# A change to a kernel

A Trainium2 kernel in raw Bass. Each change is traced through the code before it is run; then its result is given, and at the end why.

## The inputs

From the reference program:

~~~python
kernel_name = 'mk_flamingo_gated_d4_seqx_r8_8a6472'
~~~

The reference program's inputs, by name, type and shape:

~~~text
x: float32 [4, 512, 128]
ctx_1024: float32 [4, 77, 128]
mask_BxSxS2_bk0: bool [4, 512, 77]
mask_Bx1x1xS2_bf1: bool [4, 1, 1, 77]
g_xattn: float32 [4]
g_ffn: float32 [4]
L0_xattn_Wq: float32 [128, 128]
L0_xattn_bq: float32 [128]
L0_xattn_Wk: float32 [128, 128]
L0_xattn_bk: float32 [128]
L0_xattn_Wv: float32 [128, 128]
L0_xattn_bv: float32 [128]
L0_xattn_Wo: float32 [128, 128]
L0_xattn_bo: float32 [128]
L0_ffn_router_w: float32 [128, 8]
L0_ffn_router_b: float32 [8]
L0_ffn_expert_w: float32 [8, 128, 128]
L0_ffn_expert_b: float32 [8, 128]
L1_xattn_Wq: float32 [128, 128]
L1_xattn_Wk: float32 [128, 128]
L1_xattn_Wv: float32 [128, 128]
L1_xattn_gq: float32 [128]
L1_xattn_bq: float32 [128]
L1_xattn_gk: float32 [128]
L1_xattn_bk: float32 [128]
L1_xattn_gv: float32 [128]
L1_xattn_bv: float32 [128]
L1_ffn_gate_w: float32 [8, 128]
L1_ffn_wg: float32 [8, 512, 128]
L1_ffn_bg: float32 [8, 512]
L1_ffn_wi: float32 [8, 512, 128]
L1_ffn_bi: float32 [8, 512]
L1_ffn_wo: float32 [8, 128, 512]
L1_ffn_bo: float32 [8, 128]
L2_xattn_Wq: float32 [128, 1024]
L2_xattn_bq: float32 [1024]
L2_xattn_Wk: float32 [128, 1024]
L2_xattn_bk: float32 [1024]
L2_xattn_Wv: float32 [128, 1024]
L2_xattn_bv: float32 [1024]
L2_xattn_Wo: float32 [1024, 128]
L2_xattn_bo: float32 [128]
L2_ffn_g1: float32 [128]
L2_ffn_Wq: float32 [128, 128]
L2_ffn_Wdkv: float32 [128, 64]
L2_ffn_Wuk: float32 [64, 128]
L2_ffn_Wuv: float32 [64, 128]
L2_ffn_Wo: float32 [128, 128]
L2_ffn_g2: float32 [128]
L2_ffn_gate_w: float32 [128, 8]
L2_ffn_w1: float32 [8, 128, 256]
L2_ffn_w2: float32 [8, 256, 128]
L3_xattn_w_q: float32 [128, 128]
L3_xattn_b_q: float32 [128]
L3_xattn_w_k: float32 [128, 128]
L3_xattn_b_k: float32 [128]
L3_xattn_w_v: float32 [128, 128]
L3_xattn_b_v: float32 [128]
L3_xattn_w_o: float32 [128, 128]
L3_xattn_b_o: float32 [128]
L3_ffn_Wp1: float32 [128, 128]
L3_ffn_bp1: float32 [128]
L3_ffn_Wp2: float32 [128, 8]
L3_ffn_bp2: float32 [8]
L3_ffn_W1: float32 [8, 128, 256]
L3_ffn_b1: float32 [8, 256]
L3_ffn_W2: float32 [8, 256, 128]
L3_ffn_b2: float32 [8, 128]
L3_ffn_Wo: float32 [128, 128]
L3_ffn_bo: float32 [128]
~~~

## The kernel

This version passes the check below. Parts that the changes do not touch are left out, as marked.

~~~python
import numpy as np
import concourse.bass as bass
from concourse import mybir
from contextlib import ExitStack
F32 = mybir.dt.float32
BF16 = mybir.dt.bfloat16
F16 = mybir.dt.float16
I32 = mybir.dt.int32
U8 = mybir.dt.uint8
ALU = mybir.AluOpType
ACT = mybir.ActivationFunctionType
AX = mybir.AxisListType
B, S, D = 4, 512, 128
KEYS = 77
H, HD = 16, 8
HD2 = 64
P = 128
TB = S // P
NT = B * TB
HK = H * KEYS
CK = B * KEYS
NC = -(-HK // P)
LAST = HK - (NC - 1) * P
E = 8
HID1 = 512
HID2 = 256
J1, J2 = HID1 // P, HID2 // P
# ... lines 28 to 31 left out
BANK = 512
# ... lines 33 to 39 stand in the diff
TURNED = {X0: 1, F0: 1, X1: 2, F1: 1, X2: 1, MLA: 1, MOE: 1, X3: 1, F3: 1}
def before(table, s, kv):
# ... lines 42 to 48 stand in the diff
KV_SB0 = {X0: 0, X2: 2, X3: 2 + H}
FOLD = {X0: 0, X1: 1, X3: 2}
# ... lines 51 to 57 stand in the diff
        self.k = k
        self.n = k if g is None else g * u + k
        self.group = k // TB if g is None else (g + k // TB if u == TB else None)
    def slot(self, m):
# ... lines 62 to 78 left out
class Chain:
    def __init__(self, eng, sem, base=0):
        self.eng, self.sem, self.base, self.k = eng, sem, base, 0
    def link(self, ins):
        self.k += 1
        ins.then_inc(self.sem, 1)
        self.eng.wait_ge(self.sem, self.base + self.k)
GROUPS = {
# ... lines 87 to 93 stand in the diff
          ("wp1", D), ("bp1", 1), ("wp2", E), ("bp2", E), ("3fwo", D), ("3fbo", D)],
# ... lines 95 to 98 left out
for _g, _items in GROUPS.items():
    _start = _at
    for _n, _w in _items:
        PLACE[_n] = (_at, _w)
# ... lines 103 to 109 stand in the diff
            return ctx.enter_context(nc.sbuf_tensor(name, shape, dt))
        def sem(name):
            return ctx.enter_context(nc.semaphore(name))
        W = sb("W", [P, PACKED])
        def w(name, rows=P):
            a, n = PLACE[name]
            return W[0:rows, a:a + n]
        x = sb("x", [P, NT, D])
        FT = sb("FT", [P, B * S])
# ... lines 119 to 123 left out
        KBD = sb("KBD", [P, B, HK])
        VW = sb("VW", [P, B, NC, D])
        VBD = sb("VBD", [P, HK])
# ... lines 127 to 136 stand in the diff
        tg = sb("tg", [P, 8])
        stats = sb("stats", [P, NT, 6])
# ... lines 139 to 148 left out
        rec = sb("rec", [P, TB])
# ... lines 150 to 156 stand in the diff
        att_flat = att[:, :, :].rearrange("p a n -> p (a n)")
        wT_s = att_flat[0:E, 2 * HK:2 * HK + B * S].rearrange("e (i p) -> e i p", p=P)
        wT_c = PT[0:E, 0, 0:TB, :]
        G = att[:, :, :].rearrange("p a n -> p (a n)")[:, 0:12 * NT * E].rearrange("p (k t e) -> p k t e", k=12, e=E)
        xn_at = (xn_s, PT[:, 1, 4:8, :])
# ... lines 162 to 168 left out
        vT2 = att[:, 2:4, :].rearrange("p a n -> p (a n)").rearrange("p (c n) -> p c n", n=CK)
        VWT = U[:, 4096:4096 + B * HK].rearrange("p (b n) -> p b n", b=B)
# ... lines 171 to 180 stand in the diff
        mneg = C[:, 0:NT * KEYS].rearrange("p (t k) -> p t k", k=KEYS)
# ... lines 182 to 194 left out
        sg = att_flat[:, R0:R0 + 2 * S].rearrange("p (a n) -> p a n", a=2)
# ... lines 196 to 206 stand in the diff
        s_stats, s_aggr, s_ve, s_rstd, s_xn = map(sem, ("stats_done", "aggregated", "var_eps", "rstd_done", "normed"))
        turned, turned_sb = sem("turned"), sem("turned_copied")
        x_new = sem("x_new")
        gate_chain, exp_gate = sem("gate_chain"), sem("exp_gate")
        router_ps = sem("router_ps")
        w_ready, wT_ps, wT_sb, wb_ps = sem("w_ready"), sem("wT_ps"), sem("wT_sb"), sem("wb_ps")
# ... lines 213 to 216 left out
        kbd, vbd, vw_ps, vw_sb, vw_bo = map(sem, ("kbd_done", "vbd_done", "vw_ps", "vw_sb", "vw_bo"))
# ... lines 218 to 226 left out
        v_chain, v_split = sem("v_chain"), sem("v_split")
        mla_ps, v_ps, mla_sb = sem("mla_ps"), sem("v_ps"), sem("mla_sb")
        e0_staged, e0_ps, e0_read, e0_summed = map(sem, ("e0_staged", "e0_ps", "e0_read", "e0_summed"))
        up_ps, silu, gated, down_ps = map(sem, ("up_ps", "silu", "gated", "down_ps"))
# ... lines 231 to 237 stand in the diff
        def tiles_before(s):
# ... lines 239 to 247 left out
        def tok(b, i, n=1):
            return bass.ds(b * TB + i, n)
        def cols(b, n=S):
            return bass.ds(b * n, n)
# ... lines 252 to 270 left out
        def _(sp):
            for sm, n in CREDITS:
                sp.sem_inc(sm, n)
            def load(dst, src, g):
                sp.dma_start(dst, src).then_inc(ld[g], 16)
# ... lines 276 to 278 left out
            for g in "bcde":
                a, z = WIDTH[g]
                load(W[:, a:z], packed[:, a:z], g)
# ... lines 282 to 290 stand in the diff
            sp.wait_ge(x_new, XNEW0[MLA])
            load(U[:, 4096:4096 + E * SEL], w_ffn3, "f3")
            for b in range(B):
                sp.wait_ge(x_new, XNEW0[F3] + b + 1)
# ... lines 295 to 298 left out
        def _(pe):
# ... lines 300 to 306 left out
            def turn(nth, rounds, rows=P, s=None, b=0):
                pe.wait_ge(s_xn, TB * rounds)
                two = s is not None and turn_bank(s, 1) != 7
# ... lines 310 to 317 stand in the diff
                first = B if s == MLA else 0
                ahead = 1 if turn_bank(s, 1) != 7 else 0
                if s in WARM:
                    pe.wait_ge(turned_sb, TURN0[s] + 1)
# ... lines 322 to 337 left out
            def weighted_bias(n, rows):
                pe.wait_ge(w_ready, n + 1)
                for b in range(B):
                    for i in range(TB):
                        t = pe.transpose(ps[0:E, 2 + b, i * P:(i + 1) * P], w_all[:, b * TB + i, :], ident)
                    t.then_inc(wT_ps, 1)
                for b in range(B):
                    pe.wait_ge(wT_sb, n * B + b + 1)
                    for i in range(TB):
                        t = mm(ps[:, 2 + b, i * D:(i + 1) * D], wT_s[:, b * TB + i, :], rows, start=True, stop=True)
                    t.then_inc(wb_ps, 1)
# ... lines 349 to 410 left out
            def cross(s):
# ... lines 412 to 457 left out
                else:
                    pe.wait_ge(vw_sb, FOLD[s] * B + 3)
                if s == X2:
                    pe.wait_ge(bf_done, 3)
# ... lines 462 to 515 stand in the diff
                mm(ps[:, 6, :], w("0wq"), xnT_s[:, :], start=True, stop=True).then_inc(q_ps, 1)
# ... lines 517 to 538 left out
            for b in range(B):
# ... lines 540 to 547 stand in the diff
            pe.wait_ge(ld["d"], 16)
            def latents(b):
                turned_copied(MLA, b)
                mm(ps[:, 6, :], w("mwq"), xnT_s[:, :], start=True, stop=True).then_inc(mla_ps, 1)
# ... lines 552 to 589 left out
            def weigh(t):
                n = t.n
                b, h = batch_and_head(t)
                pe.wait_ge(m_summed, n + 1)
                for c, (i, j) in enumerate(BLOCKS):
                    if c % 4 == 0:
                        pe.wait_ge(m_probsT, n * 3 + c // 4 + 4)
                    for half in range(2):
                        q = mm(ps[:, 7, i * PIECES * VE:(i + 1) * PIECES * VE], PH[:, t.slot(2), half, c, :],
                               values_of(b, j, h), start=(j == 0 and half == 0), stop=(j == i and half == 1))
                q.then_inc(m_attn, 1)
# ... lines 601 to 606 left out
            for b in range(B):
# ... lines 608 to 610 left out
                           start=True, stop=True)
# ... lines 612 to 618 stand in the diff
                if b >= 3:
                    pe.wait_ge(roped, b - 2)
                mm(ps[:, 3 + b % 3, :], w("rot"), FT[:, b * S:(b + 1) * S], start=True, stop=True).then_inc(rot_ps, 1)
# ... lines 622 to 659 left out
        def _(act):
# ... lines 661 to 739 left out
            def gate_exp(n, chain, src, dst):
                act.wait_ge(gate_chain, chain)
                go(dst, src, ACT.Exp).then_inc(exp_gate, 1)
            def copy_wT(n):
                for b in range(B):
# ... lines 745 to 766 stand in the diff
                act.wait_ge(q_ps, b + 1)
                go(FT[:, cols(b)], ps[:, 6, :], ACT.Identity, bias=w("0b")[:, 0:1]).then_inc(q_sb, 1)
# ... lines 769 to 787 left out
            act.wait_ge(turned_sb, TURN0[X1] + 2 * B + 1)
            cross(X1, 1.0)
            starts(act, F1)
# ... lines 791 to 798 stand in the diff
            act.wait_ge(turned_sb, TURN0[X2] + B + 1)
            cross(X2, HD2 ** -0.5)
            starts(act, MLA)
            act.wait_ge(ld["d"], 16)
# ... lines 803 to 834 left out
            for b in range(B):
# ... lines 836 to 838 left out
                go(oT_s[b % 2][:, :], ps[:, b, :], ACT.Copy).then_inc(ot_sb, 1)
            starts(act, MOE)
# ... lines 841 to 847 stand in the diff
                act.wait_ge(q_ps, b + 2 * B + 1)
                go(FT[:, cols(b)], ps[:, 6, :], ACT.Identity, bias=w("3b")[:, 0:1]).then_inc(q_sb, 1)
# ... lines 850 to 864 left out
            def result3(t):
                act.wait_ge(r3_ps, t.n + 1)
                wait(act, o3_ps, t.n)
                go(r_s[:, :, :].rearrange("p i d -> p (i d)"), ps[:, 2, :], ACT.Identity,
                   bias=sel[:, t.slot(2), SEL - 1:SEL]).then_inc(r3_sb, 1)
            skewed_loop(act, [(gelu3, 0), (result3, 1)], B, 2)
        @block.gpsimd
# ... lines 872 to 877 stand in the diff
                at = slice(b * TB, (b + 1) * TB)
                tt(out[:, at], var[:, at], minus_half[:, :], ALU.pow).then_inc(s_rstd, 1)
# ... lines 880 to 908 left out
            pool.wait_ge(ld["m1"], 16)
            pool.tensor_scalar(C[:, 0:NT * KEYS], mask_u8[:, :], 1.0e9, -1.0e9, ALU.mult, ALU.add).then_inc(mneg_set, 1)
            roots(F0)
            values_and_roots(X1)
# ... lines 913 to 918 stand in the diff
            roots(MLA)
# ... lines 920 to 942 left out
        def _(dve):
# ... lines 944 to 961 left out
            def normed(n, n_turn, src, dst, b, rms=None, rows=P):
                dve.wait_ge(s_rstd, n + 1)
                if n_turn is not None:
                    wait(dve, turned, n_turn)
                for i in range(TB):
                    k = b * TB + i
                    if rms is not None:
                        ts(dst(i), src(i), rms[0:rows, k:k + 1], None, ALU.mult).then_inc(s_xn, 1)
                    else:
                        ts(dst(i), src(i), mv[0:rows, k, 0:1], rstd[0:rows, k:k + 1], ALU.subtract, ALU.mult)\
                            .then_inc(s_xn, 1)
            def xn_of(nth, rows=P):
                return lambda i: xn_at[nth % 2][0:rows, i, :]
            def rows_of(t, b):
                return lambda i: t[:, b * TB + i, :]
            def moments_of_x(s, first=0):
                for b in range(first, B):
                    moments(ROUND0[s] + b, rows_of(x, b), b)
# ... lines 980 to 986 stand in the diff
            def row(t, b, i):
                return t[:, tok(b, i), :].rearrange("p t d -> p (t d)")
            def block_keys(s):
                starts(dve, s)
                dst = KBD[:, :, :].rearrange("p b (h k) -> p b h k", k=KEYS)
# ... lines 992 to 1045 left out
                def update(t):
                    dve.wait_ge(attn_out, t.n + n0 + 3)
                    xt = x[:, bass.ds(t.n, 1), :].rearrange("p t d -> p (t d)")
                    stt(xt, ps[:, 6 + t.slot(2), 0:D], tg[:, LAYER[s]:LAYER[s] + 1], xt, ALU.mult, ALU.add)\
                        .then_inc(x_new, 1)
# ... lines 1051 to 1058 left out
            def gate(s, n, base, tanh):
# ... lines 1060 to 1100 left out
                if tanh is not None:
# ... lines 1102 to 1109 stand in the diff
                for b in range(B):
# ... lines 1111 to 1153 stand in the diff
            norm_x(X0)
# ... lines 1155 to 1196 left out
            cross(X1)
# ... lines 1198 to 1205 stand in the diff
            for u in range(1, 3 * H, 2):
# ... lines 1207 to 1267 left out
            for b in range(B):
# ... lines 1269 to 1271 left out
                if b >= 1:
                    dve.wait_ge(x_new, XNEW0[MLA] + b)
                    moments(ROUND0[MOE] + b - 1, rows_of(y, b - 1), b - 1, rms=b + 2)
            starts(dve, MOE)
# ... lines 1276 to 1282 stand in the diff
            dve.wait_ge(ld["rope"], 16)
            dve.wait_ge(kv_ps, KV_PS0[X3] + 3)
# ... lines 1285 to 1355 left out
def _pack(i):
    f = np.float32
    ident = np.eye(P, dtype=f)
# ... lines 1359 to 1365 left out
    v = {
        "ident": ident,
        "hm": (np.arange(P)[:, None] // HD == np.arange(H)[None, :]).astype(f),
        "desc": np.tile(np.arange(E, 0, -1, dtype=f), (P, 1)),
# ... lines 1370 to 1375 left out
        "0eb": _pad(i["L0_ffn_expert_b"]), "0rw": i["L0_ffn_router_w"], "0rb": _rows(i["L0_ffn_router_b"]),
# ... lines 1377 to 1382 stand in the diff
        "mwq": i["L2_ffn_Wq"], "mwd": i["L2_ffn_Wdkv"], "mwuk": _pad(i["L2_ffn_Wuk"]), "mwuv": _pad(i["L2_ffn_Wuv"]),
# ... lines 1384 to 1394 left out
    return np.ascontiguousarray(np.concatenate([v[n] for n in order], 1))
# ... lines 1396 to 1401 left out
def kernel(**inputs):
# ... lines 1403 to 1405 left out
    def up(a):
        return a.transpose(2, 0, 1).reshape(D, -1)
    def down(a):
        e, h, d = a.shape
        return a.reshape(e, h // P, P, d).transpose(2, 0, 1, 3).reshape(P, -1)
    def cols_of(a):
        e, h = a.shape
        return a.reshape(e, h // P, P).transpose(2, 0, 1)
# ... lines 1414 to 1421 stand in the diff
                               2).reshape(P, -1),
# ... lines 1423 to 1427 left out
    nc = _bacc.Bacc("TRN2", target_bir_lowering=False, num_devices=1)
# ... lines 1429 to 1435 stand in the diff
~~~

## The check

Each version is built for the chip and then run in the instruction-level simulator with its race detector on. The run must end, and the outputs must be finite and agree with the reference within bounds. A version can fail by a data race, a semaphore race, a deadlock, NaN or inf, wrong values, a read of memory that it has not written, or a refusal by the build. The simulator fills memory that was never written with NaN and refuses most reads of bytes that still belong to an earlier tile.

## Change 1, to the kernel above

~~~diff
--- before.py
+++ after.py
@@ -33,7 +33,15 @@
 NEG = -3.0e38
 SEL = HID2 + J2 + J2 * D + 1
 TOP1, TOP2, TOP2N = 8, 19, 18
+RANKS = 21
 LN_EPS, RMS_EPS = 1e-5, 1e-6
+K2 = 2
+SLOTS = NT * P * K2 // P + E - 1
+EXPERT = 2 * HID1 + 2 * J1 + HID1
+GATED = 2 * HID1 + 2 * J1
+LOADS = 13
+MAGIC = 12582912.0
+RING = 4
 X0, F0, X1, F1, X2, MLA, MOE, X3, F3 = range(9)
 KV1 = 2
 ROUNDS = {X0: 1, F0: 1, X1: 2, F1: 1, X2: 1, MLA: 2, MOE: 1, X3: 1, F3: 1}
@@ -42,7 +50,7 @@
     return sum(B * table[i] for i in range(s)) + (kv if s > X1 else 0)
 ROUND0 = {s: before(ROUNDS, s, KV1) + (KV1 if s == X1 else 0) for s in range(9)}
 TURN0 = {s: before(TURNED, s, KV1) + (KV1 if s == X1 else 0) for s in range(9)}
-X_NEW = {X0: NT, F0: B + NT, X1: NT, F1: B + NT * E, X2: NT, MLA: B, MOE: NT * E, X3: B + NT, F3: B}
+X_NEW = {X0: NT, F0: B + NT, X1: NT, F1: 2 * B, X2: NT, MLA: B, MOE: NT * E, X3: B + NT, F3: B}
 XNEW0 = {s: 2 + sum(X_NEW[i] for i in range(s)) for s in range(10)}
 LAYER = {X0: 0, X1: 1, X2: 2, X3: 3}
 KV_PS0 = {X0: 0, X1: 2, X2: 3, X3: 3 + H}
@@ -51,7 +59,7 @@
 WARM = {F1: 10, MLA: 18, MOE: 10, F3: 10}
 WARM_FOLD = 4
 EARLY = 3
-UNIT0 = {F1: 0, MOE: B * E * J1}
+UNIT0 = 2
 BLOCKS = [(i, j) for i in range(TB) for j in range(i + 1)]
 class Tile:
     def __init__(self, g, u, k):
@@ -87,7 +95,8 @@
     "a": [("ident", P), ("hm", H), ("desc", E), ("gates", 8), ("ctxT", CK),
           ("0wq", D), ("0wk", D), ("0wv", D), ("0wo", D), ("0b", 3), ("0bo", D)],
     "b": [("0we", E * D), ("0eb", D), ("0rw", E), ("0rb", E),
-          ("1wq", D), ("1wkv", 2 * D), ("1gb", 6), ("1gw", E), ("1bo", D)],
+          ("1wq", D), ("1wkv", 2 * D), ("1gb", 6), ("1gw", E), ("1bo", D), ("below", P), ("lane", P), ("step", NT), ("tile", SLOTS),
+          ("token", NT), ("spare", 1), ("again", E * NT), ("one", 1)],
     "c": [("2wqT", 8 * D), ("2wk", 8 * D), ("2wv", 8 * D), ("2wo", 8 * D), ("2b", 24), ("2bo", D), ("2cm", KEYS)],
     "d": [("mwq", D), ("mwd", LAT), ("mwuk", D), ("mwuv", D), ("mwo", D), ("mg", 2), ("mgw", E), ("mcm", P)],
     "e": [("3wq", D), ("3wk", D), ("3wv", D), ("3wo", D), ("3b", 3), ("3bo", D), ("rot", P),
@@ -103,7 +112,7 @@
         _at += _w
     WIDTH[_g] = (_start, _at)
 PACKED = _at
-def build(nc, x_in, packed, w_ffn1, w_moe, w_ffn3, rope, mask1, mask3, out):
+def build(nc, x_in, packed, w_ffn1, w_moe, w_ffn3, rope, mask1, mask3, normed1, sums1, out):
     ctx = ExitStack()
     with ctx:
         def sb(name, shape, dt=F32):
@@ -127,10 +136,9 @@
         att = sb("att", [P, 4, HK])
         PT = sb("PT", [P, 2, NC, P])
         C = sb("C", [P, B * HK])
-        U = sb("U", [P, 3 * E * HID1])
+        U = sb("U", [P, E * EXPERT])
         mask_u8 = sb("mask_u8", [P, NT * KEYS], U8)
         mask3_u8 = sb("mask3_u8", [P, CK], U8)
-        bo3 = sb("bo3", [P, D])
         identb = sb("identb", [P, P], BF16)
         cmaskb = sb("cmaskb", [P, HK], BF16)
         diagb = sb("diagb", [P, P], BF16)
@@ -150,7 +158,6 @@
         o_sum = sb("o_sum", [P, TB, VE])
         w_all = sb("w_all", [P, NT, E])
         w_c = sb("w_c", [P, TB, E])
-        G3 = sb("G3", [P, 6, B, E])
         hp_s = sb("hp_s", [P, B])
         chosen = sb("chosen", [P, B], I32)
         r_s = PT[:, 0, 0:TB, :]
@@ -171,10 +178,28 @@
         y = U[:, 9100:9100 + NT * D].rearrange("p (t d) -> p t d", d=D)
         cosT = U[:, 11264:11264 + S]
         sinT = U[:, 11264 + S:11264 + 2 * S]
-        WG1 = U[:, 0:E * HID1].rearrange("p (e n) -> p e n", e=E)
-        WI1 = U[:, E * HID1:2 * E * HID1].rearrange("p (e n) -> p e n", e=E)
-        WO1 = U[:, 2 * E * HID1:3 * E * HID1].rearrange("p (e j d) -> p e j d", e=E, d=D)
-        bgi = sb("bgi", [P, 2, E, J1])
+        W1E = U[:, :].rearrange("p (e n) -> p e n", e=E)
+        KBD_flat = KBD[:, :, :].rearrange("p b n -> p (b n)")
+        VW_flat = VW[:, :, :, :].rearrange("p b c n -> p (b c n)")
+        xn1 = KBD_flat[:, 0:NT * D].rearrange("p (t d) -> p t d", d=D)
+        picked = KBD_flat[:, NT * D:NT * D + RING * D].rearrange("p (r d) -> p r d", d=D)
+        pickedT = KBD_flat[:, NT * D + RING * D:NT * D + (RING + 2) * D].rearrange("p (r d) -> p r d", d=D)
+        result = KBD_flat[:, NT * D + (RING + 2) * D:NT * D + (2 * RING + 2) * D].rearrange("p (r d) -> p r d", d=D)
+        lanes = C[:, 0:K2 * NT * P].rearrange("p (n l) -> p n l", l=P)
+        entries = VW_flat[:, 0:K2 * NT * 3 * SLOTS].rearrange("p (n q j) -> p n q j", n=K2 * NT, q=3)
+        back = (KBD_flat[:, 0:NT * D].rearrange("p (t d) -> p t d", d=D),
+                VW_flat[:, 0:NT * D].rearrange("p (t d) -> p t d", d=D))
+        sg1 = FT[:, 0:2 * HID1].rearrange("p (a n) -> p a n", a=2)
+        hh1 = FT[:, 2 * HID1:4 * HID1].rearrange("p (a n) -> p a n", a=2)
+        chosen1 = att[:, :, :].rearrange("p a n -> p (a n)")[:, 12 * NT * E:12 * NT * E + 2 * EXPERT]\
+            .rearrange("p (a n) -> p a n", a=2)
+        zeros = C[:, B * HK - D:B * HK]
+        fits = VBD[:, 0:E * NT].rearrange("p (e t) -> p e t", e=E)
+        ranks = VBD[:, E * NT:2 * E * NT].rearrange("p (e t) -> p e t", e=E)
+        rk = VBD[:, 2 * E * NT:2 * E * NT + 7 * K2 * NT].rearrange("p (k n) -> p k n", k=7)
+        counts = VBD[:, 512:512 + 4 * E].rearrange("p (k e) -> p k e", k=4)
+        plan = VBD[:, 544:544 + 3 * SLOTS].rearrange("p (q j) -> p q j", q=3)
+        src_row, dst_row, owner = (VBD[:, 704 + k * SLOTS:704 + (k + 1) * SLOTS].bitcast(I32) for k in range(3))
         W1M = U[:, 0:E * HID2].rearrange("p (e n) -> p e n", e=E)
         W2M = U[:, E * HID2:2 * E * HID2].rearrange("p (e j d) -> p e j d", e=E, d=D)
         W3F = U[:, 4096:4096 + E * SEL].rearrange("p (e n) -> p e n", e=E)
@@ -196,11 +221,13 @@
         hh = att_flat[:, R0 + 2 * S:R0 + 4 * S].rearrange("p (a n) -> p a n", a=2)
         sel = att[:, 0:2, 0:SEL]
         hh3 = att_flat[:, 2 * HK:2 * HK + 2 * J2 * S].rearrange("p (a f n) -> p a f n", a=2, f=J2)
+        bo3 = att_flat[:, 2 * HK + 2 * J2 * S + 6 * B * E:2 * HK + 2 * J2 * S + 6 * B * E + D]
+        G3 = att_flat[:, 2 * HK + 2 * J2 * S:2 * HK + 2 * J2 * S + 6 * B * E].rearrange("p (k b e) -> p k b e", k=6, e=E)
         wide = PT[:, :, 0:E, :]
         hsum = PT[:, :, E, :]
         ps = ctx.enter_context(nc.psum_tensor("ps", [P, 8, BANK], F32))
         flat = ps[:, :, :].rearrange("p b n -> p (b n)")
-        ld = {g: sem(f"loaded_{g}") for g in list(GROUPS) + ["x", "f1", "bgi", "moe", "f3", "rope", "m1", "m3"]}
+        ld = {g: sem(f"loaded_{g}") for g in list(GROUPS) + ["x", "f1", "moe", "f3", "rope", "m1", "m3", "sums"]}
         consts = sem("consts")
         tanh_done = sem("tanh_done")
         bf_done = sem("bf_done")
@@ -231,7 +258,16 @@
         pol, pol_sb, sel_done, sel_chain = sem("pol"), sem("pol_sb"), sem("sel_done"), sem("sel_chain")
         h3_ps, h3_sb, r3_ps, r3_sb, o3_ps = map(sem, ("h3_ps", "h3_sb", "r3_ps", "r3_sb", "o3_ps"))
         stored, scratch_w = sem("stored"), sem("w_staged")
-        CREDITS = [(turned, 1), (turned_sb, 1), (vw_ps, 2), (vw_sb, 1), (e0_ps, 2), (e0_read, 2), (e0_summed, 2), (gated, 2), (down_ps, 2),
+        zeroed, rank_chain, counted, rank_ps = sem("zeroed"), sem("rank_chain"), sem("counted"), sem("rank_ps")
+        lanes_set, weighed, entered, plan_ps = sem("lanes_set"), sem("weighed"), sem("entered"), sem("plan_ps")
+        planned, owned, xn_out, sum_base = sem("planned"), sem("owned"), sem("xn_out"), sem("sum_base")
+        got = [sem(f"got{r}") for r in range(RING)]
+        got_ps, got_sb = sem("got_ps"), sem("got_sb")
+        gi_set, wo_set = sem("gi_set"), sem("wo_set")
+        gi_ps, silu1, gated1, out_ps, out_sb = sem("gi_ps"), sem("silu1"), sem("gated1"), sem("out_ps"), sem("out_sb")
+        added = [sem(f"added{a}") for a in range(2)]
+        summed = [sem(f"summed{b}") for b in range(B)]
+        CREDITS = [(turned, 1), (turned_sb, 1), (vw_ps, 2), (vw_sb, 1), (e0_ps, 2), (e0_read, 2), (e0_summed, 2), (up_ps, 2), (silu, 2), (down_ps, 4),
                    (m_expd, 4), (m_probsT, 3), (m_normed, 1), (m_summed, 1), (m_scores, 8), (m_probsT_ps, 6), (m_attn, 2),
                    (x_new, 2), (scores, 2), (scores_read, 1), (shifted, 1), (expd, 2), (probs, 2), (probsT_ps, 6),
                    (probsT, 3), (attn_out, 2)]
@@ -282,9 +318,23 @@
                 if g == "b":
                     load(mask_u8[:, :].rearrange("p (t k) -> p t k", k=KEYS),
                          mask1.bitcast(U8).rearrange("(t p k) -> p t k", p=P, k=KEYS), "m1")
-                    load(U[:, :], w_ffn1[:, 0:3 * E * HID1], "f1")
-                    load(bgi[:, :, :, :].rearrange("p a e j -> p (a e j)"), w_ffn1[:, 3 * E * HID1:], "bgi")
+                    load(U[:, :], w_ffn1, "f1")
             load(mask3_u8[:, :], mask3, "m3")
+            sp.wait_ge(zeroed, 1)
+            load(sums1[1].rearrange("(t p) d -> p t d", p=P), zeros[:, :].unsqueeze(1).to_broadcast([P, NT + 1, D]), "sums")
+            load(sums1[0][NT * P:(NT + 1) * P, :], zeros[:, :], "sums")
+            for b in range(B):
+                sp.wait_ge(s_xn, TB * (ROUND0[F1] + b + 1))
+                sp.dma_start(normed1[b * S:(b + 1) * S, :].rearrange("(t p) d -> p t d", p=P),
+                             xn1[:, b * TB:(b + 1) * TB, :]).then_inc(xn_out, 16)
+            sp.wait_ge(x_new, XNEW0[F1] + B)
+            sp.dma_start(sums1[0][0:NT * P, :].rearrange("(t p) d -> p t d", p=P), x[:, :, :]).then_inc(sum_base, 16)
+            for a in range(2):
+                sp.wait_ge(added[a], 16 * len(range(a, SLOTS, 2)))
+            for b in range(B):
+                for a in range(2):
+                    sp.dma_start(back[a][:, b * TB:(b + 1) * TB, :],
+                                 sums1[a][b * S:(b + 1) * S, :].rearrange("(t p) d -> p t d", p=P)).then_inc(summed[b], 16)
             sp.wait_ge(x_new, XNEW0[X2])
             load(U[:, 0:2 * E * HID2], w_moe, "moe")
             load(U[:, 11264:11264 + 2 * S], rope, "rope")
@@ -310,8 +360,8 @@
                 pe.wait_ge(turned_sb, nth if two else nth + 1)
                 bank = 7 if s is None else turn_bank(s, b)
                 for i in range(TB):
-                    t = pe.transpose(ps[:, bank, i * rows:(i + 1) * rows], xn_at[nth % 2][0:rows, i, :],
-                                     ident[0:rows, 0:rows])
+                    src = xn1[:, b * TB + i, :] if s == F1 else xn_at[nth % 2][0:rows, i, :]
+                    t = pe.transpose(ps[:, bank, i * rows:(i + 1) * rows], src, ident[0:rows, 0:rows])
                 t.then_inc(turned, 1)
             def prepare(s, after):
                 starts(pe, s)
@@ -462,54 +512,87 @@
                 if s == X3:
                     pe.wait_ge(nb_set, 1)
                 skewed_loop(pe, [(score, 0), (late_fold, 0), (product, 3), (turn_probs, 2)], NT, TB)
-            def experts(s, J, wg, wi, wo):
-                units = E * J
-                u0 = UNIT0[s]
-                bias = 1 if s == F1 else 0
-                per = E * TB + bias
-                x0 = XNEW0[s]
+            def experts():
+                units = E * J2
+                per = E * TB
+                x0 = XNEW0[MOE]
                 pe.wait_ge(x_new, x0)
                 def chunk(c):
                     def up(u):
-                        e, j = divmod(u, J)
-                        if s == F1:
-                            pe.wait_ge(gated, c * units + u0 + u + 1)
-                        else:
-                            pe.wait_ge(silu, c * units + u0 + u - 1)
-                        t = mm(ps[:, u % 2, :], wg[:, e, j * P:(j + 1) * P], FT[:, cols(c)], start=True, stop=True)
-                        if wi is not None:
-                            t = mm(ps[:, 2 + u % 2, :], wi[:, e, j * P:(j + 1) * P], FT[:, cols(c)],
-                                   start=True, stop=True)
-                        t.then_inc(up_ps, 1)
+                        e, j = divmod(u, J2)
+                        pe.wait_ge(silu, c * units + UNIT0 + u - 1)
+                        mm(ps[:, u % 2, :], W1M[:, e, j * P:(j + 1) * P], FT[:, cols(c)], start=True, stop=True)\
+                            .then_inc(up_ps, 1)
                     def down(u):
-                        e, j = divmod(u, J)
-                        if s == F1:
-                            pe.wait_ge(gated, c * units + u0 + u + 3)
-                        else:
-                            pe.wait_ge(silu, c * units + u0 + u + 1)
+                        e, j = divmod(u, J2)
+                        pe.wait_ge(silu, c * units + UNIT0 + u + 1)
                         if j == 0:
-                            pe.wait_ge(x_new, c * per + (bias if e >= 2 else 0) + (e - 1) * TB + x0)
+                            pe.wait_ge(x_new, c * per + (e - 1) * TB + x0)
                         for i in range(TB):
-                            t = mm(ps[:, 4 + e % 2, i * D:(i + 1) * D], hh[:, u % 2, i * P:(i + 1) * P], wo[:, e, j, :],
-                                   start=(j == 0 and i == 0), stop=(j == J - 1 and i == TB - 1))
+                            t = mm(ps[:, 4 + e % 2, i * D:(i + 1) * D], hh[:, u % 2, i * P:(i + 1) * P], W2M[:, e, j, :],
+                                   start=(j == 0 and i == 0), stop=(j == J2 - 1 and i == TB - 1))
                         t.then_inc(down_ps, 1)
                     up(0)
                     for u in range(1, units):
                         up(u)
-                        if s == F1 and u == 1:
-                            pe.wait_ge(scratch_w, c + 1)
-                            for i in range(TB):
-                                t = pe.transpose(ps[0:E, 6, i * P:(i + 1) * P], w_c[:, i, :], ident)
-                            t.then_inc(wT_ps, 1)
                         down(u - 1)
-                        if s == F1 and u == 2:
-                            pe.wait_ge(wT_sb, c + B + 1)
-                            for i in range(TB):
-                                t = mm(ps[:, 7, i * D:(i + 1) * D], wT_c[:, i, :], w("1bo", E), start=True, stop=True)
-                            t.then_inc(wb_ps, 1)
                     down(units - 1)
                 with pe.Fori(0, B) as c:
                     chunk(c)
+            def dispatch():
+                pe.wait_ge(counted, 1)
+                totals = ranks[:, :, NT - 1]
+                mm(ps[:, 0, 0:E], w("below"), totals, start=True, stop=True)
+                mm(ps[:, 0, E:2 * E], w("one").to_broadcast([P, P]), totals, start=True, stop=True).then_inc(rank_ps, 1)
+                weighted_bias(1, w("1bo", E))
+                for n in range(K2 * NT):
+                    if n == 0:
+                        pe.wait_ge(entered, 1)
+                        pe.wait_ge(weighed, 1)
+                    if n % NT == 0:
+                        pe.wait_ge(lanes_set, n // NT + 1)
+                    t = mm(ps[:, 1, 0:3 * SLOTS], lanes[:, n, :], entries[:, n, :, :].rearrange("p q j -> p (q j)"),
+                           start=(n == 0), stop=(n == K2 * NT - 1))
+                t.then_inc(plan_ps, 1)
+                pe.wait_ge(x_new, XNEW0[F1] + B)
+            def routed():
+                def turn_rows(j):
+                    pe.wait_ge(got[j % RING], 16 * (j // RING + 1))
+                    if j >= 2:
+                        pe.wait_ge(got_sb, j - 1)
+                    if j == 0:
+                        pe.wait_ge(planned, 1)
+                    pe.transpose(ps[:, j % 2, 0:P], picked[:, j % RING, :], ident).then_inc(got_ps, 1)
+                def up(j):
+                    k = j % 2
+                    pe.wait_ge(got_sb, j + 1)
+                    pe.wait_ge(gi_set, j + 1)
+                    if j >= 2:
+                        pe.wait_ge(gated1, (j - 1) * J1)
+                    for a in range(2):
+                        for c in range(J1):
+                            at = a * HID1 + c * P
+                            t = mm(ps[:, 2 + 2 * k + a, c * P:(c + 1) * P], chosen1[:, k, at:at + P], pickedT[:, k, :],
+                                   start=True, stop=True)
+                        t.then_inc(gi_ps, 1)
+                def down(j):
+                    k = j % 2
+                    pe.wait_ge(wo_set, j + 1)
+                    if j >= 2:
+                        pe.wait_ge(out_sb, j - 1)
+                    for c in range(J1):
+                        pe.wait_ge(gated1, j * J1 + c + 1)
+                        at = GATED + c * D
+                        t = mm(ps[:, 6 + k, 0:D], hh1[:, k, c * P:(c + 1) * P], chosen1[:, k, at:at + D],
+                               start=(c == 0), stop=(c == J1 - 1))
+                    t.then_inc(out_ps, 1)
+                for t in range(SLOTS + 2):
+                    if t < SLOTS:
+                        turn_rows(t)
+                    if 0 <= t - 1 < SLOTS:
+                        up(t - 1)
+                    if 0 <= t - 2 < SLOTS:
+                        down(t - 2)
             keys_values(X0)
             def q0(b):
                 turned_copied(X0, b)
@@ -540,8 +623,8 @@
                 turn(TURN0[X1] + B + b, ROUND0[X1] + B + b + 1)
             cross(X1)
             prepare(F1, lambda b: route(F1, b, w("1gw")))
-            pe.wait_ge(ld["f1"], 16)
-            experts(F1, J1, WG1, WI1, WO1)
+            dispatch()
+            routed()
             keys_values(X2)
             prepare(X2, None)
             cross(X2)
@@ -612,7 +695,7 @@
                 t.then_inc(yo_ps, 1)
             prepare(MOE, lambda b: route(MOE, b, w("mgw")))
             pe.wait_ge(ld["moe"], 16)
-            experts(MOE, J2, W1M, None, W2M)
+            experts()
             keys_values(X3)
             def rotate(b):
                 pe.wait_ge(q_sb, b + B + 1)
@@ -745,22 +828,41 @@
                     act.wait_ge(wT_ps, n * B + b + 1)
                     go(wT_s[:, b * TB:(b + 1) * TB, :].rearrange("e i p -> e (i p)"), ps[0:E, 2 + b, :], ACT.Copy)\
                         .then_inc(wT_sb, 1)
-            def hidden(s, J, dst):
-                units = E * J
-                u0 = UNIT0[s]
+            def hidden():
+                units = E * J2
                 with act.Fori(0, B) as c:
                     for u in range(units):
-                        e, j = divmod(u, J)
-                        if s == F1 and u == 2:
-                            act.wait_ge(wT_ps, c + B + 1)
-                            go(wT_c.rearrange("e i p -> e (i p)"), ps[0:E, 6, :], ACT.Copy).then_inc(wT_sb, 1)
-                        act.wait_ge(up_ps, c * units + u0 + u + 1)
-                        if s == F1:
-                            act.wait_ge(gated, c * units + u0 + u + 1)
-                            go(dst[:, u % 2, :], ps[:, u % 2, :], ACT.Silu, bias=bgi[:, 0, e, j:j + 1]).then_inc(silu, 1)
-                        else:
-                            act.wait_ge(down_ps, c * units + u0 + u + 1)
-                            go(dst[:, u % 2, :], ps[:, u % 2, :], ACT.Silu).then_inc(silu, 1)
+                        act.wait_ge(up_ps, c * units + UNIT0 + u + 1)
+                        act.wait_ge(down_ps, c * units + UNIT0 + u + 1)
+                        go(hh[:, u % 2, :], ps[:, u % 2, :], ACT.Silu).then_inc(silu, 1)
+            def routed():
+                def rows(j):
+                    act.wait_ge(got_ps, j + 1)
+                    if j >= 2:
+                        act.wait_ge(gi_ps, 2 * (j - 1))
+                    go(pickedT[:, j % 2, :], ps[:, j % 2, 0:P], ACT.Copy).then_inc(got_sb, 1)
+                def swish(j):
+                    k = j % 2
+                    act.wait_ge(gi_ps, 2 * j + 1)
+                    act.wait_ge(gi_set, j + 1)
+                    for c in range(J1):
+                        if j >= 2:
+                            act.wait_ge(gated1, (j - 2) * J1 + c + 1)
+                        at = 2 * HID1 + c
+                        go(sg1[:, k, c * P:(c + 1) * P], ps[:, 2 + 2 * k, c * P:(c + 1) * P], ACT.Silu,
+                           bias=chosen1[:, k, at:at + 1]).then_inc(silu1, 1)
+                def weigh(j):
+                    act.wait_ge(out_ps, j + 1)
+                    if j >= RING:
+                        act.wait_ge(added[j % 2], 16 * ((j - RING) // 2 + 1))
+                    go(result[:, j % RING, :], ps[:, 6 + j % 2, 0:D], ACT.Copy, scale=plan[:, 2, j:j + 1]).then_inc(out_sb, 1)
+                for t in range(SLOTS + 2):
+                    if t < SLOTS:
+                        rows(t)
+                    if 0 <= t - 1 < SLOTS:
+                        swish(t - 1)
+                    if 0 <= t - 2 < SLOTS:
+                        weigh(t - 2)
             keys_values(X0)
             for b in range(B):
                 turned_copy(X0, b, 0, [(xnT_s[:, :], None, None)])
@@ -791,8 +893,9 @@
             for b in range(B):
                 turned_copy(F1, b, 0, [(FT[:, cols(b)], None, None)])
             gate_exp(1, TOP1 + 12, G[:, 10, :, 0:1], G[:, 11, :, 0:1])
-            act.wait_ge(ld["bgi"], 16)
-            hidden(F1, J1, sg)
+            copy_wT(1)
+            act.wait_ge(planned, 1)
+            routed()
             keys_values(X2)
             for b in range(B):
                 turned_copy(X2, b, 0, [(FT[:, cols(b)], None, None)])
@@ -841,7 +944,7 @@
             for b in range(B):
                 turned_copy(MOE, b, 0, [(FT[:, cols(b)], w("mg")[:, 1:2], None)])
             gate_exp(2, TOP1 + TOP2 + 12, G[:, 10, :, 0:1], G[:, 11, :, 0:1])
-            hidden(MOE, J2, hh)
+            hidden()
             keys_values(X3)
             for b in range(B):
                 turned_copy(X3, b, 0, [(xnT_s[:, :], None, None)])
@@ -872,6 +975,7 @@
         def _(pool):
             tt = pool.tensor_tensor
             pool.memset(minus_half[:, :], -0.5).then_inc(consts, 1)
+            pool.memset(zeros[:, :], 0.0).then_inc(zeroed, 1)
             pool.wait_ge(consts, 1)
             def root(n, b, var=ve, out=rstd):
                 pool.wait_ge(s_ve, n + 1)
@@ -913,6 +1017,30 @@
             roots(X1, 1)
             cross(X1)
             roots(F1)
+            pool.wait_ge(rank_chain, RANKS)
+            tt(entries[:, :, 2, :], entries[:, :, 0, :], rk[:, 5, :].unsqueeze(2).to_broadcast([P, K2 * NT, SLOTS]),
+               ALU.mult).then_inc(weighed, 1)
+            pool.wait_ge(planned, 1)
+            pool.wait_ge(xn_out, 16 * B)
+            def pick(j):
+                if j >= RING:
+                    pool.wait_ge(got_ps, j - RING + 1)
+                pool.indirect_dma_start(picked[:, j % RING, :], None, normed1,
+                                        bass.IndirectOffsetOnAxis(src_row[:, j:j + 1], 0)).then_inc(got[j % RING], 16)
+            def give(j):
+                pool.wait_ge(out_sb, j + 1)
+                if j >= 2:
+                    pool.wait_ge(added[j % 2], 16 * (j // 2))
+                pool.indirect_dma_start(sums1[j % 2], bass.IndirectOffsetOnAxis(dst_row[:, j:j + 1], 0),
+                                        result[:, j % RING, :], None, compute_op=ALU.add).then_inc(added[j % 2], 16)
+            for j in range(RING):
+                pick(j)
+            pool.wait_ge(ld["sums"], 32)
+            pool.wait_ge(sum_base, 16)
+            for j in range(SLOTS):
+                give(j)
+                if j + RING < SLOTS:
+                    pick(j + RING)
             roots(X2)
             cross(X2)
             starts(pool, MLA)
@@ -980,7 +1108,10 @@
             def norm_x(s, first=0):
                 moments_of_x(s, first)
                 for b in range(B):
-                    normed(ROUND0[s] + b, TURN0[s] + b, rows_of(x, b), xn_of(TURN0[s] + b), b)
+                    if s == F1:
+                        normed(ROUND0[s] + b, None, rows_of(x, b), rows_of(xn1, b), b)
+                    else:
+                        normed(ROUND0[s] + b, TURN0[s] + b, rows_of(x, b), xn_of(TURN0[s] + b), b)
             def norm_y(s, n, rms):
                 for b in range(B):
                     normed(n + b, TURN0[s] + b, rows_of(y, b), xn_of(TURN0[s] + b), b, rms=rms)
@@ -1102,8 +1233,8 @@
                     c.link(ts(one(5), one(5), tanh, None, ALU.mult))
                 c.link(tt(one(6), ex, one(5), ALU.mult))
                 c.link(tt(g(7), oh1, wide_(one(5)), ALU.mult))
-                c.link(tt(g(8), g(8), wide_(one(6)), ALU.mult))
-                tt(w_all[:, :, :], g(7), g(8), ALU.add).then_inc(w_ready, 1)
+                c.link(tt(g(9), g(8), wide_(one(6)), ALU.mult))
+                tt(w_all[:, :, :], g(7), g(9), ALU.add).then_inc(w_ready, 1)
                 dve.wait_ge(w_ready, n + 1)
                 assert c.k == (TOP2 if s == F1 else TOP2N), c.k
             def add_weighted_bias(n):
@@ -1111,43 +1242,125 @@
                     dve.wait_ge(wb_ps, n * B + b + 1)
                     xb = x[:, tok(b, 0, TB), :]
                     tt(xb, xb, ps[:, 2 + b, :].rearrange("p (i d) -> p i d", d=D), ALU.add).then_inc(x_new, 1)
-            def experts(s, J, acc):
-                units = E * J
-                u0 = UNIT0[s]
-                bias = 1 if s == F1 else 0
-                per = E * TB + bias
-                x0 = XNEW0[s]
-                w0 = 0 if s == F1 else B
-                dve.wait_ge(w_ready, 3 if s == MOE else 2)
+            def experts():
+                units = E * J2
+                per = E * TB
+                x0 = XNEW0[MOE]
+                dve.wait_ge(w_ready, 3)
                 with dve.Fori(0, B) as c:
                     dve.wait_ge(x_new, c * per + x0)
                     v.tensor_copy(w_c[:, :, :], w_all[:, tok(c, 0, TB), :]).then_inc(scratch_w, 1)
-                    dve.wait_ge(scratch_w, c + w0 + 1)
-                    def gate_unit(u):
-                        e, j = divmod(u, J)
-                        dve.wait_ge(silu, c * units + u0 + u + 1)
-                        dve.wait_ge(down_ps, c * units + u0 + u + 1)
-                        stt(hh[:, u % 2, :], ps[:, 2 + u % 2, :], bgi[:, 1, e, j:j + 1], sg[:, u % 2, :],
-                            ALU.add, ALU.mult).then_inc(gated, 1)
-                    def add_expert(e):
-                        dve.wait_ge(down_ps, c * units + u0 + (e + 1) * J + 2)
-                        if s == F1 and e == 0:
-                            dve.wait_ge(wb_ps, c + B + 1)
-                            xb = x[:, tok(c, 0, TB), :]
-                            tt(xb, xb, ps[:, 7, :].rearrange("p (i d) -> p i d", d=D), ALU.add).then_inc(x_new, 1)
-                        if e + bias >= 1:
-                            dve.wait_ge(x_new, c * per + bias + e * TB + x0)
+                    dve.wait_ge(scratch_w, c + 1)
+                    for e in range(E):
+                        dve.wait_ge(down_ps, c * units + UNIT0 + (e + 1) * J2 + 2)
+                        if e >= 1:
+                            dve.wait_ge(x_new, c * per + e * TB + x0)
                         for i in range(TB):
-                            a = row(acc, c, i)
+                            a = row(y, c, i)
                             stt(a, ps[:, 4 + e % 2, i * D:(i + 1) * D], w_c[:, i, e:e + 1], a, ALU.mult, ALU.add)\
                                 .then_inc(x_new, 1)
-                    for e in range(E):
-                        for j in range(J):
-                            if s == F1:
-                                gate_unit(e * J + j)
-                            if j == 0 and e > 0:
-                                add_expert(e - 1)
-                    add_expert(E - 1)
+            def dispatch():
+                c = Chain(dve, rank_chain)
+                both = G[:, 5:9:3, :, :]
+                c.link(tt(fits[:, :, :], G[:, 5, :, :].rearrange("p t e -> p e t"),
+                          G[:, 8, :, :].rearrange("p t e -> p e t"), ALU.add))
+                flat_of = lambda a: a.rearrange("p e t -> p (e t)")
+                v.tensor_tensor_scan(flat_of(ranks), w("again"), flat_of(fits), 0.0, ALU.mult, ALU.add)\
+                    .then_inc(counted, 1)
+                dve.wait_ge(counted, 1)
+                dve.wait_ge(rank_ps, 1)
+                c.link(tt(fits[:, :, :], ps[:, 0, E:2 * E].unsqueeze(2).to_broadcast([P, E, NT]),
+                          w("step").unsqueeze(1).to_broadcast([P, E, NT]), ALU.is_gt))
+                c.link(v.tensor_reduce(counts[:, 0, :], fits[:, :, :], AX.X, ALU.add))
+                c.link(v.tensor_tensor_scan(counts[:, 1, :], w("one").to_broadcast([P, E]), counts[:, 0, :], 0.0,
+                                            ALU.mult, ALU.add))
+                c.link(tt(counts[:, 2, :], counts[:, 1, :], counts[:, 0, :], ALU.subtract))
+                c.link(stt(counts[:, 3, :], counts[:, 2, :], float(P), ps[:, 0, 0:E], ALU.mult, ALU.add))
+                c.link(stt(fits[:, :, :], ranks[:, :, :], -1.0, counts[:, 3, :].unsqueeze(2).to_broadcast([P, E, NT]),
+                           ALU.add, ALU.add))
+                slot = G[:, 0:2, :, :]
+                c.link(tt(slot, both, fits[:, :, :].rearrange("p e t -> p t e").unsqueeze(1).to_broadcast([P, K2, NT, E]),
+                          ALU.mult))
+                r = lambda k: rk[:, k, :]
+                c.link(v.tensor_reduce(r(0), slot.rearrange("p k t e -> p (k t) e"), AX.X, ALU.add))
+                c.link(ts(r(1), r(0), -(P - 1) / 2, 1.0 / P, ALU.add, ALU.mult))
+                c.link(ts(r(2), r(1), MAGIC, None, ALU.add))
+                c.link(ts(r(1), r(2), MAGIC, float(P), ALU.subtract, ALU.mult))
+                c.link(tt(r(3), r(0), r(1), ALU.subtract))
+                c.link(ts(r(4), r(1), 1.0 / P, None, ALU.mult))
+                w1, w2 = rk[:, 5, 0:NT], rk[:, 5, NT:2 * NT]
+                c.link(v.tensor_copy(w1.unsqueeze(2), G[:, 3, :, 5:6]))
+                c.link(v.tensor_copy(w2.unsqueeze(2), G[:, 3, :, 6:7]))
+                c.link(v.tensor_copy(rk[:, 6, :].rearrange("p (k t) -> p k t", k=K2),
+                                     w("token").unsqueeze(1).to_broadcast([P, K2, NT])))
+                fit = lambda a: a.unsqueeze(1).to_broadcast([P, SLOTS, E])
+                owned_by = C[:, 4096:4096 + SLOTS * E].rearrange("p (j e) -> p j e", e=E)
+                c.link(tt(owned_by, w("tile").unsqueeze(2).to_broadcast([P, SLOTS, E]), fit(counts[:, 1, :]), ALU.is_ge))
+                c.link(v.tensor_reduce(plan[:, 0, :], owned_by, AX.X, ALU.add))
+                c.link(ts(owner[:, :], plan[:, 0, :], float(E - 1), 0.0, ALU.min, ALU.max))
+                wide_n = lambda a: a.unsqueeze(2).to_broadcast([P, K2 * NT, SLOTS])
+                c.link(tt(entries[:, :, 0, :], wide_n(r(4)), w("tile").unsqueeze(1).to_broadcast([P, K2 * NT, SLOTS]),
+                          ALU.is_equal))
+                tt(entries[:, :, 1, :], entries[:, :, 0, :], wide_n(r(6)), ALU.mult).then_inc(entered, 1)
+                for k in range(K2):
+                    at = slice(k * NT, (k + 1) * NT)
+                    tt(lanes[:, at, :], rk[:, 3, at].unsqueeze(2).to_broadcast([P, NT, P]),
+                       w("lane").unsqueeze(1).to_broadcast([P, NT, P]), ALU.is_equal).then_inc(lanes_set, 1)
+                assert c.k == RANKS, c.k
+                add_weighted_bias(1)
+                dve.wait_ge(plan_ps, 1)
+                row_ps = ps[:, 1, 0:3 * SLOTS].rearrange("p (q j) -> p q j", q=3)
+                v.tensor_copy(src_row[:, :], row_ps[:, 1, :])
+                v.tensor_copy(plan[:, 2, :], row_ps[:, 2, :])
+                ts(plan[:, 0, :], row_ps[:, 0, :], -1.0, w("spare"), ALU.add, ALU.mult).then_inc(owned, 1)
+                dve.wait_ge(owned, 1)
+                tt(dst_row[:, :], plan[:, 0, :], row_ps[:, 1, :], ALU.add).then_inc(planned, 1)
+                dve.wait_ge(planned, 1)
+            def routed():
+                held = {}
+                def expert(j):
+                    if j not in held:
+                        _, values = nc.values_load_multi_w_load_instructions(
+                            owner[0:1, j:j + LOADS], engines=[mybir.EngineType.DVE], min_val=0, max_val=E - 1,
+                            skip_runtime_bounds_check_because="owner is clamped to the experts above")
+                        held.clear()
+                        held.update({j + i: a for i, a in enumerate(values)})
+                    return W1E[:, bass.ds(held[j], 1), :].rearrange("p e n -> p (e n)")
+                def take_gi(j):
+                    if j >= 2:
+                        dve.wait_ge(gi_ps, 2 * (j - 1))
+                        dve.wait_ge(silu1, (j - 1) * J1)
+                        dve.wait_ge(gated1, (j - 1) * J1)
+                    v.tensor_copy(chosen1[:, j % 2, 0:GATED], expert(j)[:, 0:GATED]).then_inc(gi_set, 1)
+                def take_wo(j):
+                    if j >= 2:
+                        dve.wait_ge(out_ps, j - 1)
+                    v.tensor_copy(chosen1[:, j % 2, GATED:EXPERT], expert(j)[:, GATED:EXPERT]).then_inc(wo_set, 1)
+                def gate_rows(j):
+                    k = j % 2
+                    dve.wait_ge(gi_ps, 2 * j + 2)
+                    dve.wait_ge(gi_set, j + 1)
+                    if j >= 2:
+                        dve.wait_ge(out_ps, j - 1)
+                    for c in range(J1):
+                        dve.wait_ge(silu1, j * J1 + c + 1)
+                        at = 2 * HID1 + J1 + c
+                        stt(hh1[:, k, c * P:(c + 1) * P], ps[:, 3 + 2 * k, c * P:(c + 1) * P], chosen1[:, k, at:at + 1],
+                            sg1[:, k, c * P:(c + 1) * P], ALU.add, ALU.mult).then_inc(gated1, 1)
+                dve.wait_ge(ld["f1"], 16)
+                take_gi(0)
+                take_wo(0)
+                take_gi(1)
+                for j in range(SLOTS):
+                    if j + 1 < SLOTS:
+                        take_wo(j + 1)
+                    gate_rows(j)
+                    if j + 2 < SLOTS:
+                        take_gi(j + 2)
+                for b in range(B):
+                    dve.wait_ge(summed[b], 32)
+                    at = slice(b * TB, (b + 1) * TB)
+                    tt(x[:, at, :], back[0][:, at, :], back[1][:, at, :], ALU.add).then_inc(x_new, 1)
             dve.wait_ge(ld["a"], 16)
             v.tensor_copy(identb[:, :], w("ident")).then_inc(bf_done, 1)
             dve.wait_ge(ld["x"], 16)
@@ -1198,8 +1411,8 @@
             starts(dve, F1)
             norm_x(F1, EARLY)
             gate(F1, 1, TOP1, tg[:, 5:6])
-            dve.wait_ge(ld["bgi"], 16)
-            experts(F1, J1, x)
+            dispatch()
+            routed()
             starts(dve, X2)
             moments_of_x(X2)
             dve.wait_ge(ld["c"], 16)
@@ -1276,7 +1489,7 @@
             moments(ROUND0[MOE] + B - 1, rows_of(y, B - 1), B - 1, rms=B + 2)
             norm_y(MOE, ROUND0[MOE], rstd)
             gate(MOE, 2, TOP1 + TOP2, None)
-            experts(MOE, J2, y)
+            experts()
             starts(dve, X3)
             dve.wait_ge(ld["e"], 16)
             dve.wait_ge(ld["m3"], 16)
@@ -1377,6 +1590,14 @@
         "1wq": i["L1_xattn_Wq"], "1wkv": np.concatenate([i["L1_xattn_Wk"], i["L1_xattn_Wv"]], 1),
         "1gb": np.stack([i["L1_xattn_" + k] for k in ("gq", "bq", "gk", "bk", "gv", "bv")], 1),
         "1gw": i["L1_ffn_gate_w"].T, "1bo": _pad(i["L1_ffn_bo"]),
+        "below": np.triu(np.ones((P, P), f), 1),
+        "lane": np.tile(np.arange(P, dtype=f), (P, 1)),
+        "step": np.tile(np.arange(NT, dtype=f) * P, (P, 1)),
+        "tile": np.tile(np.arange(SLOTS, dtype=f), (P, 1)),
+        "token": np.arange(NT, dtype=f)[None, :] * P + np.arange(P, dtype=f)[:, None],
+        "spare": -(NT * P + np.arange(P, dtype=f))[:, None],
+        "again": np.tile((np.arange(E * NT) % NT > 0).astype(f), (P, 1)),
+        "one": np.ones((P, 1), f),
         "2wqT": two(i["L2_xattn_Wq"].T), "2wk": i["L2_xattn_Wk"], "2wv": i["L2_xattn_Wv"], "2wo": two(i["L2_xattn_Wo"]),
         "2b": np.concatenate([_columns(i["L2_xattn_" + k]) for k in ("bq", "bk", "bv")], 1),
         "2bo": _rows(i["L2_xattn_bo"], KEYS), "2cm": causal,
@@ -1414,8 +1635,9 @@
     arrays = {
         "x": i["x"].reshape(B * S, D),
         "packed": _pack(i),
-        "ffn1": np.concatenate([up(i["L1_ffn_wg"]), up(i["L1_ffn_wi"]), down(i["L1_ffn_wo"].transpose(0, 2, 1)),
-                                cols_of(i["L1_ffn_bg"]).reshape(P, -1), cols_of(i["L1_ffn_bi"]).reshape(P, -1)], 1),
+        "ffn1": np.concatenate([up(i["L1_ffn_wg"]).reshape(P, E, HID1), up(i["L1_ffn_wi"]).reshape(P, E, HID1),
+                                cols_of(i["L1_ffn_bg"]), cols_of(i["L1_ffn_bi"]),
+                                down(i["L1_ffn_wo"].transpose(0, 2, 1)).reshape(P, E, HID1)], 2).reshape(P, -1),
         "moe": np.concatenate([i["L2_ffn_w1"].transpose(1, 0, 2).reshape(D, -1), down(i["L2_ffn_w2"])], 1),
         "ffn3": np.concatenate([i["L3_ffn_W1"].transpose(1, 0, 2), cols_of(i["L3_ffn_b1"]),
                                 down(i["L3_ffn_W2"]).reshape(P, E, J2 * D), i["L3_ffn_b2"].T[:, :, None]],
@@ -1429,7 +1651,9 @@
     args = {k: nc.dram_tensor(k, a.shape, mybir.dt.from_np(a.dtype), kind="ExternalInput").ap()
             for k, a in arrays.items()}
     out = nc.dram_tensor("out_x", (B * S, D), F32, kind="ExternalOutput").ap()
+    normed1 = nc.dram_tensor("normed1", (NT * P, D), F32, kind="Internal").ap()
+    sums1 = [nc.dram_tensor(f"sums1_{a}", ((NT + 1) * P, D), F32, kind="Internal").ap() for a in range(2)]
     build(nc, args["in_x"], args["in_packed"], args["in_ffn1"], args["in_moe"], args["in_ffn3"], args["in_rope"],
-          args["in_mask1"], args["in_mask3"], out)
+          args["in_mask1"], args["in_mask3"], normed1, sums1, out)
     r = _run(nc, [arrays], core_ids=[0])
     return r.results[0]["out_x"].reshape(B, S, D)
~~~

### Trace

1. Hunks in order.
 - Constants: SLOTS = 16·128·2/128 + 7 = 39, EXPERT = 1544, GATED = 1032, RING 4, LOADS 13; X_NEW[F1] = 8; UNIT0 = 2.
 - Packed group "b" gains 457 columns.
 - `U` grows to 12352 columns; `bo3` and `G3` become views of `att`; `bgi` goes.
 - New views in KBD, VW, C, VBD, FT and att.
 - New semaphores and changed CREDITS.
 - SP: zero fills, `normed1`, `sums1`, read-back.
 - PE, ACT, Pool and DVE: dense F1 replaced by `dispatch` and `routed`; `experts` and `hidden` keep MOE only.
 - gate: `g(9)` instead of `g(8)`; host packing; DRAM tensors.

2. Sizes. KBD is 4928 wide: xn1 to 2048, picked 2560, pickedT 2816, result 3328. VW is 4·10·128 = 5120; entries need 32·117 = 3744. C is 4928: lanes 4096, owned_by to 4408, zeros from 4800. VBD is 1232: rk to 480, counts to 544, plan to 661, the integer rows to 821. att is 4928: chosen1 1536 to 4624; G3 4512 to 4704; bo3 to 4832. Growth is 256 + 1828 − 512 − 768 − 256 = 548 bytes per partition. The total cannot be formed.

3. Does the Chain assert hold? Links: fits, is_gt, reduce, scan, subtract and two stt make 7; slot, reduce, five rank steps make 14; w1, w2, token 17; owned_by, reduce, owner 20; entries plane 0 makes 21 = RANKS. The gate still has the same number of links.

4. Rank arithmetic. `below` is strictly upper, so PE gives the sum over lower partitions; "one" gives totals. The scan multiplier `again` is 0 at t = 0, restarting per expert. Position = tile base·128 + below + rank − 1. With r = 128, (128 − 63.5)/128 = 0.504 rounds to 1; with r = 127, 0.496 rounds to 0. Tile and lane are right. Tiles per expert are at most ceil sums, 32 + 7 = 39. The ownership count `tile >= cumulative` gives the expert, clamped to 7.

5. Plan. `lanes[:, n, :]` contracted with `entries` over 32 matmuls gives occupied flag, token and weight, 117 columns of bank 1. An empty lane has flag 0: (0 − 1)·(−(2048 + p)) = 2048 + p, a distinct spare row inside 17·128. Its source row is 0 and its weight 0, so it adds 0. Entries plane 2 comes from Pool after `rank_chain >= 21`; PE waits `entered`, `weighed` and each `lanes_set`.

6. Does `g(8)` keep a one-hot for dispatch? It is no longer multiplied in place; `g(9)` takes the product. Whether `g(9)` holds something live stands in left-out lines.

7. wT_s (att 2464 to 4512) overlaps chosen1. DVE writes chosen1 after `add_weighted_bias(1)`, which waits `wb_ps` 5 to 8, after PE's last read. Closed. The wT counts n·B + b + 1 = 5 to 8 follow F0's 4.

8. Banks in routed. Bank 1 is read by DVE until `planned`, which PE awaits at j = 0. Turn j waits `got_sb >= j − 1`, the copy of j − 2. `up(j)` on banks 2+2k and 3+2k waits `gated1 >= 4(j − 1)`, all gates of j − 2, which followed the Silu reads. `down(j)` on bank 6+k waits `out_sb >= j − 1`. ACT and DVE read different banks. The first write to banks 2 to 5 follows `x_new` XNEW0[F1] + B, so the bias adds are finished.

9. Buffers. `rows(j)` waits `gi_ps 2(j − 1)`: pickedT free. `take_gi(2)` waits gi_ps 2, silu1 4, gated1 4: PE, ACT and DVE are done with j = 0. `take_wo(2)` waits out_ps 1. hh1 waits out_ps j − 1; sg1 waits gated1. `result[j % 4]` at j = 4 waits added[0] >= 16, give(0). `picked` slot reuse waits got_ps.

10. Is there a wait cycle? At t = 4 PE needs pick(4), behind give(0), behind weigh(0), behind down(0), issued at t = 2. DVE at j = 1 does take_wo(2), needing down(0); that needs up(1) first, with gi_set 2, already issued as take_gi(1). Last: DVE j = 38 gates only, PE down(38) at t = 40, weigh(38), give(38). No cycle appears.

11. Accumulating DMA. The Trainium skill's DMA page warns that an accumulate reads its destination and writes later, so another access between is lost. give(j) waits added[j % 2] >= 16·(j // 2), so each table has one in flight; parities use separate tables. Even slots number 20 and odd 19, and SP waits 320 and 304. Rows within one scatter are distinct. Zeros and the x base are awaited before give(0). Gather semaphores are per ring slot; xn_out is awaited only at its full 64, summed at 32.

12. Read-back. back[0] covers xn1, whose store and turns precede; back[1] covers entries, read before plan_ps. DVE adds into x after summed[b]; SP's read of x precedes through sum_base, give, added. x_new gets 4 + 4 = 8.

13. Register loads: owner j = 0, 13, 26. take_wo(12) at loop j = 11 comes before take_gi(13) clears `held`; take_wo(25) at 24 precedes take_gi(26). The last range 26 to 38 fits 39 columns.

14. MOE counters. up(2) waits silu 3 with credit 2: unit 0 done. ACT unit 2 waits down_ps 5 with credit 4: down 0 done. DVE e = 0 waits 2 + 2 + 2 = 6: both units. scratch_w starts at c + 1 as F1 no longer uses it. All agree.

15. `zeros` is set by Pool, SP waits `zeroed`. Who else touches C's tail before that DMA ends is in left-out lines; mneg ends at 1232.

16. bo3 and G3: their writers and readers are left out, so whether att is free when they are written is not shown. They lie behind hh3, the F3 view.

17. After routed, PE enters `keys_values(X2)`; whether it first waits for weigh(38), which reads bank 6, stands in left-out lines, and so do those banks. ACT writes to KBD there would meet give(38) unless a wait in left-out lines orders them; the shown vT2 lies in att, not KBD, and att's last PE reader finishes before weigh(38).

18. Weighing: no printed line shows a fault. Riskiest new access is the scatter-add into `sums1`, closed by `pool.wait_ge(added[j % 2], 16 * (j // 2))`. Residual doubt lies with moved bo3, C's tail and the X2 bank hand-over. The forecast is a pass.

Verdict before the run: it passes the check (chance of passing: 71 in 100).

### Result

The version passed the check. It also gave the right result on a Trainium2 chip.

## Why change 1 passed

A near version deadlocked:

~~~text
DeadlockException: Deadlock detected!
simulate(): machine quiescent with 5 timeline(s) still parked — deadlock:
  Core 0: PE waits for ACT, ACT waits for PE.
  The program has branches, so an instruction said to be still to come may never run.
  Core 0: PE is stuck at I-11048 (FusedRegOps, just before kernel.py:524): silu (Sem188) is 2 and must be >= 3. ACT I-6317 (Activation, kernel.py:837) would add 1, but comes 2 instructions after I-6316, where ACT is stuck; 15 more instructions would add to it.
[cut]
~~~

From that version to this one:

~~~diff
--- before.py
+++ after.py
@@ -41,5 +41,5 @@
 GATED = 2 * HID1 + 2 * J1
 LOADS = 13
-MAGIC = 8388608.0
+MAGIC = 12582912.0
 RING = 4
 X0, F0, X1, F1, X2, MLA, MOE, X3, F3 = range(9)
@@ -521,10 +521,10 @@
                     def up(u):
                         e, j = divmod(u, J2)
-                        pe.wait_ge(silu, c * units + UNIT0 + u + 1)
+                        pe.wait_ge(silu, c * units + UNIT0 + u - 1)
                         mm(ps[:, u % 2, :], W1M[:, e, j * P:(j + 1) * P], FT[:, cols(c)], start=True, stop=True)\
                             .then_inc(up_ps, 1)
                     def down(u):
                         e, j = divmod(u, J2)
-                        pe.wait_ge(silu, c * units + UNIT0 + u + 3)
+                        pe.wait_ge(silu, c * units + UNIT0 + u + 1)
                         if j == 0:
                             pe.wait_ge(x_new, c * per + (e - 1) * TB + x0)
~~~

The change removes dense F1 from `experts`, which once supplied the `silu` counts under MOE; MOE now starts from the credit `(silu, 2)` and `UNIT0 = 2`. The easiest place to break is therefore the offset in `up`.

The passing line is `pe.wait_ge(silu, c * units + UNIT0 + u - 1)`. At c = 0, up(0) asks for 1 and up(1) for 2, both met by the credit, and up(2) asks for 3, which is Silu of unit 0, the last reader of bank 0. Across the loop edge, up(0) at c = 1 asks for 17, which is unit 14 done, again bank 0's last reader. `down(0)` asks for 3, so the Silu output of unit 0 exists.

The near version has `+ 1` in `up`. At c = 0, u = 0 it asks for 3 while only the credit 2 exists: "silu (Sem188) is 2 and must be >= 3". The Silu that would add 1 stands behind where ACT is stuck, likely `act.wait_ge(up_ps, c * units + UNIT0 + u + 1)`, needing 3 with credit 2, which only up(0) raises. The "15 more instructions" are the rest of the 16 units. Its `+ 3` in `down` would ask for 5 at down(0); PE never got there, so that is not run. The third line that differs, `MAGIC`, enters only the rank rounding in `dispatch`; no wait count uses it, so it has no part in this deadlock.

The rule comes from the code and the message: a wait may ask only for credits plus increments that can run before it.

The trace in hindsight. The forecast was right. Step 14 decided it: it recounted the MOE waits against the credits (`silu` 3 with credit 2, `down_ps` 5 with credit 4, 6 for both units of the first expert), and all hold. It sampled up(2) and not up(0), the trip where the near version stops; up(0) asks for 1.



Step 6 (whether `g(9)` is live), step 15 (the tail of `C`), step 16 (`bo3` and `G3` in `att`) and step 17 (the hand-over to X2) rested on left-out lines. The simulator pass settles that no fault of these kinds was reported there; the chip run shows a right result separately, without proving each order.

To carry over. When a change removes a phase that fed a counter shared with a later loop, recompute that loop's first waits from the new credits and offset, trip 0 first, and then the first reuse of each buffer and the loop edge.
